# A change to a kernel

A Trainium2 kernel in raw Bass. Each change is traced through the code before it is run; then its result is given, and at the end why.

## The inputs

From the reference program:

~~~python
kernel_name = 'mk_gnn_resnorm_d1_gnn_r64_535133'
_drawn_inputs = setup_inputs
def setup_inputs(seed: int=0):
    np.random.seed(seed)
    _w = jnp.asarray
    def _rec_inputs():
        import jax
        import jax.numpy as jnp
        _gk = jax.random.key(seed)
        x = -0.0002117 + 1 * jax.random.normal(jax.random.fold_in(_gk, 1), (100000, 256), jnp.float32)
        src = jax.random.randint(jax.random.fold_in(_gk, 2), (25000,), 0, 100000, jnp.int32)
        dst = jax.random.randint(jax.random.fold_in(_gk, 3), (25000,), 0, 100000, jnp.int32)
        _o = jnp.argsort(dst, stable=True)
        src = src[_o]
        dst = dst[_o]
        return (x, src, dst)
    x, src, dst = _rec_inputs()
    def _L0_gnn_setup():
        import jax, jax.numpy as jnp
        import numpy as np
        N_NODES = 100000
        N_EDGES = 25000
        D_FEAT = 256
        HIDDEN = 256
        OUT = 256
        def _glorot(key, shape):
            fan_in, fan_out = shape
            lim = np.sqrt(6.0 / (fan_in + fan_out))
            return jax.random.uniform(key, shape, jnp.float32, -lim, lim)
        def _sage_conv(x, src, dst, W_l, b_l, W_r):
            msgs = x[src]
            agg = jax.ops.segment_sum(msgs, dst, num_segments=N_NODES)
            deg = jax.ops.segment_sum(jnp.ones((src.shape[0],), x.dtype), dst, num_segments=N_NODES)
            mean = agg / jnp.maximum(deg, 1.0)[:, None]
            return mean @ W_l + b_l + x @ W_r
        key = jax.random.key(seed)
        ks = jax.random.split(key, 8)
        x = jax.random.normal(ks[0], (N_NODES, D_FEAT), jnp.float32)
        edge_index = jax.random.randint(ks[1], (2, N_EDGES), 0, N_NODES, jnp.int64)
        return {'x': x, 'edge_index': edge_index, 'W1_l': _glorot(ks[2], (D_FEAT, HIDDEN)), 'b1': jnp.zeros((HIDDEN,), jnp.float32), 'W1_r': _glorot(ks[3], (D_FEAT, HIDDEN)), 'W2_l': _glorot(ks[4], (HIDDEN, HIDDEN)), 'b2': jnp.zeros((HIDDEN,), jnp.float32), 'W2_r': _glorot(ks[5], (HIDDEN, HIDDEN)), 'W3': _glorot(ks[6], (HIDDEN, OUT)), 'b3': jnp.zeros((OUT,), jnp.float32)}
    _L0_gnn_all = _L0_gnn_setup()
    _L0_gnn_in = {k: v for k, v in _L0_gnn_all.items() if k in ('W1_l', 'b1', 'W1_r', 'W2_l', 'b2', 'W2_r', 'W3', 'b3')}
    del _L0_gnn_all
    return {'x': x, 'src': src, 'dst': dst, 'L0_gnn_W1_l': _L0_gnn_in['W1_l'], 'L0_gnn_b1': _L0_gnn_in['b1'], 'L0_gnn_W1_r': _L0_gnn_in['W1_r'], 'L0_gnn_W2_l': _L0_gnn_in['W2_l'], 'L0_gnn_b2': _L0_gnn_in['b2'], 'L0_gnn_W2_r': _L0_gnn_in['W2_r'], 'L0_gnn_W3': _L0_gnn_in['W3'], 'L0_gnn_b3': _L0_gnn_in['b3']}
def setup_inputs(seed=0):
    import zlib
    import numpy as np
    out = dict(_drawn_inputs(seed))
    spreads = {'L0_gnn_b1': (0.0, 0.1), 'L0_gnn_b2': (0.0, 0.1), 'L0_gnn_b3': (0.0, 0.1)}
    factors = {}
    for name, (base, spread) in spreads.items():
        noise = np.random.default_rng([zlib.crc32(name.encode()), seed]).standard_normal(out[name].shape)
        drawn = base * np.exp(spread * noise) if base else spread * noise
        out[name] = jnp.asarray(drawn.astype(out[name].dtype))
    for name, factor in factors.items():
        out[name] = (out[name] * factor).astype(out[name].dtype)
    return out
~~~

## The kernel

This version passes the check below. Parts that the changes do not touch are left out, as marked.

~~~python
from contextlib import ExitStack
import concourse.bass as bass
from concourse import mybir
P = 128
S = 4
G = S * P
U = 4
EPS = 1e-5
FAR = 1 << 20
def build(nc, x, src, dst, W1_l, b1, W1_r, W2_l, b2, W2_r, W3, b3, out):
    f32, f32r, i32 = mybir.dt.float32, mybir.dt.float32r, mybir.dt.int32
    ALU, ACT = mybir.AluOpType, mybir.ActivationFunctionType
    N, D = x.shape
    E = src.shape[0]
    K = D // P
    NG = -(-N // G)
    NI = NG // U
    NE = -(-E // G)
    EP = NE * G
    NT = EP // P
    Q = EP // 256
    QF, QR = E // 256, E % 256
    assert NG == NI * U and NE == NI and NT == 2 * Q and N < FAR and QF == Q - 1 and D == 256
    HALF = NE
    MIDDLE = HALF // 2
    X1R, X2R, X3, X1L, X2L = range(5)
    with ExitStack() as ctx:
        def sb(name, shape, dt=f32):
            return ctx.enter_context(nc.sbuf_tensor(name, shape, dt))
        def pb(name):
            return ctx.enter_context(nc.psum_tensor(name, [P, K, G], f32))
        def sem(name):
            return ctx.enter_context(nc.semaphore(name))
        h_tab = nc.dram_tensor("h_tab", [2 * EP, D], f32, kind="Internal").ap()
        xdb_tab = nc.dram_tensor("xdb_tab", [EP, D], f32, kind="Internal").ap()
        slot_tab = nc.dram_tensor("slot_tab", [N, 1], i32, kind="Internal").ap()
        seg_tab = nc.dram_tensor("seg_tab", [NE, 2, G], f32, kind="Internal").ap()
        ident = sb("ident", [P, P])
        w_raw = sb("w_raw", [P, 5, K, D])
# ... lines 40 to 45 stand in the diff
        xb = sb("xb", [P, 2, S, D])
        xt_hi = sb("xt_hi", [P, 2, K, G], f32r)
        xt_lo = sb("xt_lo", [P, 2, K, G], f32r)
        h_full = sb("h_full", [P, 2, K, G])
        h_hi = sb("h_hi", [P, 2, K, G], f32r)
        h_lo = sb("h_lo", [P, 2, K, G], f32r)
        y = sb("y", [P, 2, S, D])
        o = sb("o", [P, 2, S, D])
        stats = sb("stats", [P, S, 6])
        mv = sb("mv", [P, 2, S, 2])
        sd = sb("sd", [P, 2, S])
# ... lines 57 to 63 stand in the diff
        run = sb("run", [P, K, G])
        mean = sb("mean", [P, K, G])
        mean_hi = sb("mean_hi", [P, K, G], f32r)
        mean_lo = sb("mean_lo", [P, K, G], f32r)
        src_h = sb("src_h", [P, S, D])
        dst_h = sb("dst_h", [P, S, D])
        xdb = sb("xdb", [P, S, D])
        idx = sb("idx", [P, 3, NT], i32)
        own = sb("own", [P, NT], i32)
        base = sb("base", [P, NT], i32)
        slots = sb("slots", [P, NT], i32)
        h_row = sb("h_row", [P, NT], i32)
# ... lines 76 to 78 left out
        ps_x, ps_h1, ps_h2, ps_y = pb("ps_x"), pb("ps_h1"), pb("ps_h2"), pb("ps_y")
        ps_h = [ps_h1, ps_h2]
        pre = h_full[:, :, :, :].rearrange("p a k g -> p (a k g)")
# ... lines 82 to 92 left out
        w_in, b_in, made, cleared, e_in = (sem(n) for n in ("w_in", "b_in", "made", "cleared", "e_in"))
        w_hi_ok, w_ok, prep, turned_pre, idx_ok = (sem(n) for n in ("w_hi_ok", "w_ok", "prep", "turned_pre", "idx_ok"))
        seg_out, fill_out = sem("seg_out"), sem("fill_out")
        x_in = [sem(f"x_in{u}") for u in range(U)]
        y_out = [sem(f"y_out{b}") for b in range(2)]
        xt_ps, xhi_ok, xlo_ok = sem("xt_ps"), sem("xhi_ok"), sem("xlo_ok")
        l_ps = [sem("l1_ps"), sem("l2_ps")]
        l3_ps = sem("l3_ps")
        hf_ok = [sem("h1f_ok"), sem("h2f_ok")]
        hhi_ok = [sem("h1hi_ok"), sem("h2hi_ok")]
        hlo_ok = [sem("h1lo_ok"), sem("h2lo_ok")]
        xb_ok, y_ok, stats_ok, mv_ok, sd_ok, rs_ok, nb_ok, o_ok = (sem(n) for n in (
            "xb_ok", "y_ok", "stats_ok", "mv_ok", "sd_ok", "rs_ok", "nb_ok", "o_ok"))
        xs_in, xd_in, seg_in = sem("xs_in"), sem("xd_in"), sem("seg_in")
        xs_ps, xd_ps, src_ps, dst_ps = sem("xs_ps"), sem("xd_ps"), sem("src_ps"), sem("dst_ps")
        xsf_ok, xdf_ok = sem("xsf_ok"), sem("xdf_ok")
        xshi_ok, xdhi_ok, mhi_ok = sem("xshi_ok"), sem("xdhi_ok"), sem("mhi_ok")
        run_ok, mean_ok, xs_ok, xd_ok, mlo_ok = (sem(n) for n in ("run_ok", "mean_ok", "xs_ok", "xd_ok", "mlo_ok"))
        src_ok, dst_ok, xdb_ok = sem("src_ok"), sem("dst_ok"), sem("xdb_ok")
        src_out, dst_out, xdb_out = sem("src_out"), sem("dst_out"), sem("xdb_out")
        stage_ok, tab_out, slot_in, slots_ok = (sem(n) for n in ("stage_ok", "tab_out", "slot_in", "slots_ok"))
        row_ok = sem("row_ok")
        c_hs_in = [sem(f"c_hs_in{b}") for b in range(2)]
        c_hd_in = [sem(f"c_hd_in{b}") for b in range(2)]
        c_xb_in = [sem(f"c_xb_in{b}") for b in range(2)]
        c_seg_in = [sem(f"c_seg_in{b}") for b in range(2)]
# ... lines 119 to 126 stand in the diff
            if not (isinstance(value, int) and value <= 0):
                eng.wait_ge(s, value)
        def rows(t, g):
            first = min(g * G, N - G) if isinstance(g, int) else g * G
            return t[bass.ds(first, G), :].rearrange("(p s) d -> p s d", s=S)
        def slots_of(t, j, start=0):
            first = j * G + start
            return t[bass.ds(first, G), :].rearrange("(s p) d -> p s d", p=P)
# ... lines 135 to 139 left out
        def edge_passes(eng, step):
            for j in range(5):
                step(j, j % 2, 2)
            with eng.Fori(0, (NE - 7) // 2) as m:
                step(m * 2 + 5, 1, 2)
                step(m * 2 + 6, 0, 2)
            step(NE - 2, 1, 1)
            step(NE - 1, 0, 0)
        def slot_use(j, parity, n=16):
# ... lines 149 to 155 stand in the diff
            for n, w in enumerate((W1_r, W2_r, W3, W1_l, W2_l)):
                sp.dma_start(w_raw[:, n], w.rearrange("(k p) n -> p k n", p=P)).then_inc(w_in, 16)
# ... lines 158 to 164 stand in the diff
            sp.dma_start(slot_tab.rearrange("(p c) a -> p (c a)", p=125), fill[0:125, :]).then_inc(fill_out, 16)
            sp.wait_ge(prep, PREP_RDEG)
            for h in range(2):
                sp.dma_start(seg_tab[:, 0, h * 256:(h + 1) * 256], same[h:Q:2, :]).then_inc(seg_out, 16)
                sp.dma_start(seg_tab[:, 1, h * 256:(h + 1) * 256], rdeg[h:Q:2, :]).then_inc(seg_out, 16)
            sp.wait_ge(seg_out, 64)
            def store(g, b):
                sp.wait_ge(o_ok, g + 1)
                sp.dma_start(rows(out, g), o[:, b]).then_inc(y_out[b], 16)
            def edge_store(i, u):
                if u == 0:
                    sp.wait_ge(xdb_ok, i + 1)
                    sp.dma_start(slots_of(xdb_tab, i), xdb[:, :, :]).then_inc(xdb_out, 16)
                if u == 2:
                    sp.wait_ge(src_ok, (i + 1) * K)
                    sp.dma_start(slots_of(h_tab, i, EP), src_h[:, :, :]).then_inc(src_out, 16)
                if u == 3:
                    sp.wait_ge(dst_ok, (i + 1) * K)
                    sp.dma_start(slots_of(h_tab, i), dst_h[:, :, :]).then_inc(dst_out, 16)
            def body(i, first, last):
                for u in range(U):
                    g = i * U + u
                    if not first:
                        sp.wait_ge(xt_ps, (g - U + 1) * K)
                        sp.wait_ge(xb_ok, g - U + 1)
                        sp.dma_start(xn[:, u], rows(x, g)).then_inc(x_in[u], 16)
                    if not first:
                        store(g - U, u % 2)
                        edge_store(i - 1, u)
                    if u == 1:
                        after(sp, mean_ok, i)
                        sp.dma_start(seg[:, :, :].rearrange("p a g -> p (a g)"),
                                     seg_tab[bass.ds(i, 1), :, :].rearrange("j a g -> j (a g)").to_broadcast([P, 2 * G]))\
                            .then_inc(seg_in, 16)
            passes(sp, body)
            for g in range(NG - U, NG):
                if g == NG - 1:
                    sp.wait_ge(y_out[(g - 1) % 2], 16 * (NG // 2))
                store(g, g % 2)
                edge_store(NE - 1, g % U)
            sp.wait_ge(dst_out, 16 * NE)
            sp.wait_ge(src_out, 16 * NE)
            sp.wait_ge(xdb_out, 16 * NE)
            sp.wait_ge(mean_ok, NI)
            sp.wait_ge(xb_ok, NG)
            sp.wait_ge(xt_ps, NG * K)
            sp.wait_ge(y_ok, NG * K)
            def load(j, b):
                after(sp, c_hd_ps, (j - 1) * K)
                sp.dma_start(xn[:, 2 + b], slots_of(h_tab, j)).then_inc(c_hd_in[b], 16)
                after(sp, c_mean_ok, j - 1)
                sp.dma_start(seg_of(b), seg_tab[bass.ds(j, 1), :, :].rearrange("j a g -> j (a g)").to_broadcast([P, 2 * G]))\
                    .then_inc(c_seg_in[b], 16)
            def load_x(j, b):
                after(sp, c_y_ok, (j - 1) * K)
                sp.dma_start(xb[:, b], slots_of(xdb_tab, j)).then_inc(c_xb_in[b], 16)
            load(0, 0)
            load(1, 1)
            load_x(0, 0)
            def step(j, b, left):
                if left > 1:
                    load(j + 2, b)
                if left:
                    load_x(j + 1, 1 - b)
            edge_passes(sp, step)
        @block.gpsimd
        def _(pool):
            staged = pool.alloc_register("staged")
            pool.reg_mov(staged, 1)
            def wait_staged():
                pool.wait_ge(stage_ok, pool.snap(staged, min_val=1, max_val=10 * NE))
# ... lines 236 to 244 left out
            nc.gpsimd.memset(run[:, :, :], 0.0).then_inc(cleared, 1)
# ... lines 246 to 248 left out
            nc.gpsimd.affine_select(out=ident[:, :], in_=ident[:, :], compare_op=ALU.not_equal, fill=1.0,
                                    base=0, pattern=[[-1, P]], channel_multiplier=1).then_inc(cleared, 1)
            nc.gpsimd.iota(own[:, :], [[P, NT]], base=0, channel_multiplier=1).then_inc(cleared, 1)
            nc.gpsimd.iota(base[:, :], [[P, NT]], base=EP, channel_multiplier=1).then_inc(cleared, 1)
# ... lines 253 to 259 stand in the diff
                if kind == 1:
                    after(pool, xdb_ok, i)
                nc.gpsimd.tensor_copy(e_stage[:, kind], idx[:, kind, bass.ds(i * S, S)]).then_inc(stage_ok, 1)
                wait_staged()
# ... lines 264 to 267 left out
            def note_slots(n):
                after(pool, tab_out, 16 * S * n)
# ... lines 270 to 276 left out
            def keep_slots(m):
                pool.wait_ge(slot_in, 16 * S * (m + 1))
                nc.gpsimd.tensor_copy(slots[:, bass.ds(m * S, S)], t_stage[:, 2]).then_inc(slots_ok, 1)
            def look_up(m):
                if isinstance(m, int) and m == 0:
                    pool.wait_ge(tab_out, 16 * S * NE)
# ... lines 283 to 296 left out
            def normalise(b):
                for s in range(S):
                    ins = nc.gpsimd.tensor_scalar(o[:, b, s], y[:, b, s], rs[:, b, s:s + 1], nb[:, b, s:s + 1], ALU.mult, ALU.add)
                ins.then_inc(o_ok, 1)
            def body(i, first, last, phase):
                for u in range(U):
# ... lines 303 to 305 left out
                    if not first:
                        pool.wait_ge(y_out[b], 8 * (g - 2 - b))
                    pool.wait_ge(x_in[u], 16 * (i + 1))
                    after(pool, y_ok, (g - 1) * K)
                    nc.gpsimd.tensor_tensor(xb[:, b], xn[:, u],
                                            b3_row[:, :].unsqueeze(1).to_broadcast([P, S, D]), ALU.add).then_inc(xb_ok, 1)
                    if not (first and u < 2):
                        normalise(b)
                    if u == 0:
                        pool.wait_ge(xd_in, 16 * S * (i + 1))
                        after(pool, xdb_out, 16 * i)
                        nc.gpsimd.tensor_tensor(xdb[:, :, :], xe[:, 1],
                                                b3_row[:, :].unsqueeze(1).to_broadcast([P, S, D]), ALU.add).then_inc(xdb_ok, 1)
# ... lines 319 to 328 left out
            with pool.Fori(1, MIDDLE) as i:
                body(i, False, False, 0)
            body(MIDDLE, False, False, 1)
            with pool.Fori(MIDDLE + 1, NI - 1) as i:
# ... lines 333 to 348 stand in the diff
                nc.gpsimd.tensor_copy(c_stage[:, b, 0], h_row[:, bass.ds(j * S, S)]).then_inc(stage_ok, 1)
                wait_staged()
                for s in range(S):
                    nc.gpsimd.indirect_dma_start(
                        out=xn[:, b, s], out_offset=None, in_=h_tab,
                        in_offset=bass.IndirectOffsetOnAxis(ap=c_stage[:, b, 0, s:s + 1], axis=0)).then_inc(c_hs_in[b], 16)
            def scatter(j, b):
                after(pool, c_out[b], 0 if isinstance(j, int) and j < 2 else slot_use(j - 2, b, 16 * S))
                nc.gpsimd.tensor_copy(c_stage[:, b, 1], idx[:, 2, bass.ds(j * S, S)]).then_inc(stage_ok, 1)
                wait_staged()
                pool.wait_ge(c_o_ok, pool.snap(scattered, min_val=1, max_val=NE))
                pool.reg_add(scattered, scattered, 1)
                for s in range(S):
                    nc.gpsimd.indirect_dma_start(
                        out=out, out_offset=bass.IndirectOffsetOnAxis(ap=c_stage[:, b, 1, s:s + 1], axis=0),
                        in_=o[:, b, s], in_offset=None, bounds_check=N - 1, oob_is_err=False).then_inc(c_out[b], 16)
            scattered = pool.alloc_register("scattered")
# ... lines 366 to 371 stand in the diff
                if not (isinstance(j, int) and j < 3):
                    scatter(j - 3, 1 - b)
                if not left:
# ... lines 375 to 379 left out
            pool.wait_ge(c_o_ok, pool.snap(scattered) - 1)
            pool.wait_ge(c_out[0], 16 * S * (NE // 2 + 1))
            pool.wait_ge(c_out[1], 16 * S * (NE // 2))
        @block.scalar
        def _(act):
# ... lines 385 to 391 left out
            act.dma_start(e_int[1:QF, 2], dst[255:FULL - 1].rearrange("(q j) -> q j", j=256)).then_inc(e_in, 16)
            act.dma_start(e_int[QF:Q, 2, 0:QR + 1], dst[FULL - 1:E].rearrange("(a j) -> a j", a=1)).then_inc(e_in, 16)
            act.dma_start(e_int[0:QF, 3], dst[1:FULL + 1].rearrange("(q j) -> q j", j=256)).then_inc(e_in, 16)
# ... lines 395 to 401 stand in the diff
                for k in range(K):
                    act.wait_ge(xt_ps, g * K + k + 1)
                    nc.scalar.copy(xt_hi[:, b, k], ps_x[:, k]).then_inc(xhi_ok, 1)
            def evac_h(g, n):
                for k in range(K):
                    act.wait_ge(l_ps[n], g * K + k + 1)
                    nc.scalar.activation(h_full[:, n, k], ps_h[n][:, k], ACT.Relu, bias=bias[:, n, k:k + 1]).then_inc(hf_ok[n], 1)
                    act.wait_ge(hf_ok[n], g * K + k + 1)
                    nc.scalar.copy(h_hi[:, n, k], h_full[:, n, k]).then_inc(hhi_ok[n], 1)
            def deviation(g, b):
                act.wait_ge(mv_ok, g + 1)
                nc.scalar.activation(sd[:, b], mv[:, b, :, 1], ACT.Sqrt, bias=eps[:, :]).then_inc(sd_ok, 1)
            def edges(i, u):
# ... lines 415 to 444 stand in the diff
                for u in range(U):
                    g = i * U + u
                    if first and u == 0:
                        evac_x(g, 0)
                    evac_h(g, 0)
                    edges(i, u)
                    if not (first and u < 2):
                        deviation(g - 2, u % 2)
                    if not (last and u == U - 1):
                        evac_x(g + 1, (u + 1) % 2)
                    evac_h(g, 1)
                    edge_parts(i, u)
                if last:
                    deviation(NG - 2, 0)
                    deviation(NG - 1, 1)
            passes(act, body)
# ... lines 461 to 473 stand in the diff
            def second(j, b):
                for k in range(K):
                    after(act, c_hlo_ok, (j - 1) * K + k + 1)
                    act.wait_ge(c_l2_ps, j * K + k + 1)
# ... lines 478 to 486 stand in the diff
                act.wait_ge(y_out[b], 16 * (NG // 2))
            front(0, 0)
            mean_high(0, 0)
# ... lines 490 to 502 stand in the diff
            done = [0]
            def link(ins):
                done[0] += 1
                ins.then_inc(prep, 1)
# ... lines 507 to 512 left out
            link(nc.vector.tensor_tensor_scan(count, same, ones[0:Q, :], 0.0, ALU.mult, ALU.add))
            link(nc.vector.tensor_tensor_scan(whole, same, ones[0:Q, :], 1.0, ALU.mult, ALU.mult))
# ... lines 515 to 519 left out
            link(nc.vector.tensor_tensor_scan(rows3[0:1, 2, 0:Q], rows3[0:1, 1, 0:Q], rows3[0:1, 0, 0:Q], 0.0, ALU.mult, ALU.add))
# ... lines 521 to 524 left out
            link(nc.vector.scalar_tensor_tensor(count, whole, rows3[0:Q, 1, 0:1], count, ALU.mult, ALU.add))
            link(nc.vector.reciprocal(rdeg[0:Q, :], count))
            assert done[0] == PREP_RDEG
            link(nc.vector.tensor_copy(e_idx[0:Q, 0], p_src))
            link(nc.vector.tensor_scalar(e_idx[0:Q, 1], p_dst, float(N - 1), None, ALU.min))
            link(nc.vector.tensor_scalar(p_prev, p_dst, float(-FAR), None, ALU.add))
# ... lines 531 to 543 stand in the diff
            assert done[0] + 1 == PREP_END
            def low_x(g, b):
                for k in range(K):
                    dve.wait_ge(xhi_ok, g * K + k + 1)
                    nc.vector.tensor_tensor(xt_lo[:, b, k], ps_x[:, k], xt_hi[:, b, k].bitcast(f32), ALU.subtract).then_inc(xlo_ok, 1)
            def low_h(g, n):
                for k in range(K):
                    dve.wait_ge(hhi_ok[n], g * K + k + 1)
                    nc.vector.tensor_tensor(h_lo[:, n, k], h_full[:, n, k], h_hi[:, n, k].bitcast(f32), ALU.subtract).then_inc(hlo_ok[n], 1)
            def residual(g, b, l3, y_s):
                for k in range(K):
                    dve.wait_ge(l3, g * K + k + 1)
                    nc.vector.tensor_tensor(y[:, b, 2 * k:2 * k + 2].rearrange("p s d -> p (s d)"), ps_y[:, k],
                                            xb[:, b, 2 * k:2 * k + 2].rearrange("p s d -> p (s d)"), ALU.add).then_inc(y_s, 1)
            def moments(g, b, y_s, stats_s, mv_s):
                dve.wait_ge(y_s, (g + 1) * K)
                for s in range(S):
                    ins = nc.vector.bn_stats(stats[:, s], y[:, b, s])
                ins.then_inc(stats_s, 1)
                dve.wait_ge(w_hi_ok, 1)
                dve.wait_ge(stats_s, g + 1)
                for s in range(S):
                    ins = nc.vector.bn_aggr(mv[:, b, s], stats[:, s])
                ins.then_inc(mv_s, 1)
            def factors(g, b, sd_s, rs_s, nb_s):
                dve.wait_ge(sd_s, g + 1)
                nc.vector.reciprocal(rs[:, b], sd[:, b]).then_inc(rs_s, 1)
                dve.wait_ge(rs_s, g + 1)
                nc.vector.scalar_tensor_tensor(nb[:, b], mv[:, b, :, 0], -1.0, rs[:, b], ALU.mult, ALU.mult).then_inc(nb_s, 1)
            def residual_rows(g, b):
                dve.wait_ge(xb_ok, g + 1)
                after(dve, o_ok, g - 1)
                residual(g, b, l3_ps, y_ok)
            def moments_rows(g, b):
# ... lines 578 to 598 stand in the diff
                for u in range(U):
                    g = i * U + u
                    if first and u == 0:
                        low_x(g, 0)
# ... lines 603 to 608 stand in the diff
                        residual_rows(g - 1, (u + 1) % 2)
                    low_h(g, 1)
                    if not (first and u == 0):
                        moments_rows(g - 1, (u + 1) % 2)
# ... lines 613 to 626 stand in the diff
                for k in range(K):
                    dve.wait_ge(c_hs_ok, j * K + k + 1)
                    dve.wait_ge(c_run_ok, j * K + k + 1)
                    nc.vector.tensor_tensor_scan(run[:, k], marks, h_full[:, 0, k], run[:, k, G - 1:G], ALU.mult, ALU.add)\
                        .then_inc(c_run_ok, 1)
                dve.wait_ge(c_run_ok, (j + 2) * K)
# ... lines 633 to 641 stand in the diff
            def residual_edges(j, b):
                dve.wait_ge(c_xb_in[b], slot_use(j, b))
# ... lines 644 to 673 stand in the diff
            pe.wait_ge(cleared, 8)
            pe.wait_ge(prep, PREP_ENDS)
            for n in range(2):
                ins = nc.tensor.transpose(ps_y[:, 0, n * P:(n + 1) * P], tr[:, n], ident[:, :])
            ins.then_inc(turned_pre, 1)
# ... lines 679 to 681 left out
            for c in range(6):
                ins = nc.tensor.transpose(ps_h1[:, c // S, c % S * P:(c % S + 1) * P], e_idx[:, c // 2, c % 2 * P:(c % 2 + 1) * P], ident[:, :])
            ins.then_inc(turned_pre, 1)
            pe.wait_ge(w_ok, 1)
            pe.wait_ge(idx_ok, 6)
            def turn(ps, rows_of, k):
                for s in range(S):
                    ins = nc.tensor.transpose(ps[:, k, s * P:(s + 1) * P], rows_of[:, s, k * P:(k + 1) * P], ident[:, :])
                return ins
            def columns(parts, ps, m):
                first = True
                for w, hi, lo in parts:
                    for k in range(K):
                        for wx, a in ((w_hi, hi), (w_lo, hi), (w_hi, lo)):
                            end = k == K - 1 and a is lo and w == parts[-1][0]
                            ins = nc.tensor.matmul(ps[:, m], wx[:, w, k, m * P:(m + 1) * P], a[:, k], start=first, stop=end)
                            first = False
                return ins
            def by_rows(parts, ps, s):
                first = True
                for w, hi, lo in parts:
                    for k in range(K):
                        for a, wx in ((hi, w_hi), (hi, w_lo), (lo, w_hi)):
                            end = k == K - 1 and a is lo and w == parts[-1][0]
                            ins = nc.tensor.matmul(ps[:, s // 2, s % 2 * D:(s % 2 + 1) * D], a[:, k, s * P:(s + 1) * P],
# ... lines 707 to 709 left out
            def turn_rows(i, u, g):
                pe.wait_ge(x_in[u], 16 * (i + 1))
                for k in range(K):
                    turn(ps_x, xn[:, u], k).then_inc(xt_ps, 1)
            def last_layer(g, b, low_ok, y_s, l3):
                pe.wait_ge(low_ok, (g + 1) * K)
                for s in range(S):
                    if s % 2 == 0:
                        after(pe, y_s, (g - 1) * K + s // 2 + 1)
                    ins = by_rows([(X3, h_hi[:, b], h_lo[:, b])], ps_y, s)
                    if s % 2:
                        ins.then_inc(l3, 1)
            def edges(i, u):
                xs, xd = (xe_hi[:, 0], xe_lo[:, 0]), (xe_hi[:, 1], xe_lo[:, 1])
                if u == 0:
                    pe.wait_ge(xs_in, 16 * S * (i + 1))
                    for k in range(K):
                        turn(ps_x, xe[:, 0], k).then_inc(xs_ps, 1)
                if u == 1:
                    pe.wait_ge(xd_in, 16 * S * (i + 1))
                    for k in range(K):
                        turn(ps_x, xe[:, 1], k).then_inc(xd_ps, 1)
                if u == 2:
                    pe.wait_ge(xs_ok, i + 1)
                    for s in range(S):
                        ins = by_rows([(X1R, *xs)], ps_x, s)
                        if s % 2:
                            ins.then_inc(src_ps, 1)
                if u == 3:
                    pe.wait_ge(mlo_ok, i + 1)
                    pe.wait_ge(xd_ok, i + 1)
                    for s in range(S):
                        ins = by_rows([(X1R, *xd), (X1L, mean_hi, mean_lo)], ps_x, s)
                        if s % 2:
                            ins.then_inc(dst_ps, 1)
            def ps_x_free(i, u):
                if u == 0:
                    pe.wait_ge(xsf_ok, (i + 1) * K)
                if u == 1:
                    pe.wait_ge(xdf_ok, (i + 1) * K)
                if u == 2:
                    pe.wait_ge(src_ok, (i + 1) * K)
                if u == 3:
                    pe.wait_ge(dst_ok, (i + 1) * K)
            def body(i, first, last):
                for u in range(U):
# ... lines 756 to 760 left out
                    for m in range(K):
                        columns([(X1R, xt_hi[:, u % 2], xt_lo[:, u % 2])], ps_h1, m).then_inc(l_ps[0], 1)
# ... lines 763 to 765 left out
                    if not (last and u == U - 1):
                        ps_x_free(i, u)
                        turn_rows(i + (u + 1) // U, (u + 1) % U, g + 1)
                    pe.wait_ge(hlo_ok[0], (g + 1) * K)
                    after(pe, hf_ok[1], g * K)
                    for m in range(K):
                        columns([(X2R, h_hi[:, 0], h_lo[:, 0])], ps_h2, m).then_inc(l_ps[1], 1)
                if last:
                    last_layer(NG - 1, 1, hlo_ok[1], y_ok, l3_ps)
            passes(pe, body)
            pe.wait_ge(dst_ok, NE * K)
            pe.wait_ge(hf_ok[1], NG * K)
            pe.wait_ge(y_ok, NG * K)
            def turn_edges(j, b):
                pe.wait_ge(c_hs_in[b], slot_use(j, b, 16 * S))
                after(pe, c_hs_ok, j * K)
# ... lines 782 to 788 stand in the diff
            def step(j, b, left):
                if left:
                    turn_edges(j + 1, 1 - b)
                pe.wait_ge(c_mlo_ok, j + 1)
                pe.wait_ge(c_hdlo_ok, (j + 1) * K)
                after(pe, c_hf_ok, j * K)
                for m in range(K):
                    columns([(X2R, xe_hi[:, b], xe_lo[:, b]), (X2L, xt_hi[:, b], xt_lo[:, b])], ps_h2, m).then_inc(c_l2_ps, 1)
                if not (isinstance(j, int) and j == 0):
                    last_layer(j - 1, 1 - b, c_hlo_ok, c_y_ok, c_l3_ps)
                if not left:
# ... lines 800 to 827 left out
~~~

## The check

Each version is built for the chip and then run in the instruction-level simulator with its race detector on. The run must end, and the outputs must be finite and agree with the reference within bounds. A version can fail by a data race, a semaphore race, a deadlock, NaN or inf, wrong values, a read of memory that it has not written, or a refusal by the build. The simulator fills memory that was never written with NaN and refuses most reads of bytes that still belong to an earlier tile.

## Change 1, to the kernel above

~~~diff
--- before.py
+++ after.py
@@ -40,6 +40,7 @@
         w_hi = sb("w_hi", [P, 5, K, D], f32r)
         w_lo = sb("w_lo", [P, 5, K, D], f32r)
         bias = sb("bias", [P, 2, K])
+        b1_row = sb("b1_row", [P, D])
         b3_row = sb("b3_row", [P, D])
         eps = sb("eps", [P, 1])
         xn = sb("xn", [P, U, S, D])
@@ -57,7 +58,7 @@
         rs = sb("rs", [P, 2, S])
         nb = sb("nb", [P, 2, S])
         xe = sb("xe", [P, 2, S, D])
-        xe_full = sb("xe_full", [P, K, G])
+        xe_full = sb("xe_full", [P, 2, K, G])
         xe_hi = sb("xe_hi", [P, 2, K, G], f32r)
         xe_lo = sb("xe_lo", [P, 2, K, G], f32r)
         seg = sb("seg", [P, 2, G])
@@ -119,8 +120,8 @@
         c_out = [sem(f"c_out{b}") for b in range(2)]
         c_hs_ps, c_hd_ps, c_l2_ps, c_l3_ps = (sem(n) for n in (
             "c_hs_ps", "c_hd_ps", "c_l2_ps", "c_l3_ps"))
-        c_hs_ok, c_hdf_ok, c_hdhi_ok, c_hdlo_ok, c_run_ok, c_mean_ok, c_mhi_ok, c_mlo_ok = (sem(n) for n in (
-            "c_hs_ok", "c_hdf_ok", "c_hdhi_ok", "c_hdlo_ok", "c_run_ok", "c_mean_ok", "c_mhi_ok", "c_mlo_ok"))
+        c_hs_ok, c_hdhi_ok, c_hdlo_ok, c_run_ok, c_mean_ok, c_mhi_ok, c_mlo_ok = (sem(n) for n in (
+            "c_hs_ok", "c_hdhi_ok", "c_hdlo_ok", "c_run_ok", "c_mean_ok", "c_mhi_ok", "c_mlo_ok"))
         c_hf_ok, c_hhi_ok, c_hlo_ok, c_y_ok, c_stats_ok, c_mv_ok, c_sd_ok, c_rs_ok, c_nb_ok, c_o_ok = (sem(n) for n in (
             "c_hf_ok", "c_hhi_ok", "c_hlo_ok", "c_y_ok", "c_stats_ok", "c_mv_ok", "c_sd_ok", "c_rs_ok", "c_nb_ok", "c_o_ok"))
         def after(eng, s, value):
@@ -149,7 +150,6 @@
             return n * ((j - parity) // 2 + 1) if isinstance(j, int) else (j - parity + 2) * (n // 2)
         def seg_of(b):
             return (seg[:, :, :].rearrange("p a g -> p (a g)"), src_h[:, :, :].rearrange("p s d -> p (s d)"))[b]
-        hd_full = dst_h[:, :, :].rearrange("p (k a) d -> p k (a d)", k=K)
         block = ctx.enter_context(nc.Block())
         @block.sync
         def _(sp):
@@ -158,7 +158,8 @@
             for n, b in enumerate((b1, b2)):
                 for k in range(K):
                     sp.dma_start(bias[:, n, k:k + 1], b[k * P:(k + 1) * P].rearrange("(p a) -> p a", a=1)).then_inc(b_in, 16)
-            sp.dma_start(b3_row[:, :], b3.rearrange("(a n) -> a n", a=1).to_broadcast([P, D])).then_inc(b_in, 16)
+            for row, b in ((b1_row, b1), (b3_row, b3)):
+                sp.dma_start(row[:, :], b.rearrange("(a n) -> a n", a=1).to_broadcast([P, D])).then_inc(b_in, 16)
             for u in range(U):
                 sp.dma_start(xn[:, u], rows(x, u)).then_inc(x_in[u], 16)
             sp.wait_ge(cleared, 4)
@@ -253,7 +254,7 @@
             pool.wait_ge(cleared, 10)
             pool.wait_ge(idx_ok, 6)
             pool.wait_ge(fill_out, 16)
-            pool.wait_ge(b_in, 80)
+            pool.wait_ge(b_in, 96)
             def gather(i, kind, ps, landed):
                 after(pool, landed, 16 * S * i)
                 after(pool, ps, i * K)
@@ -333,16 +334,15 @@
                 body(i, False, False, 2)
             body(NI - 1, False, True, 2)
             keep_slots(NE - 1)
-            for b in range(2):
-                pool.wait_ge(nb_ok, NG - 1 + b)
+            def normalise_last(g, b):
+                pool.wait_ge(nb_ok, g + 1)
                 pool.wait_ge(y_out[b], 16 * (NG // 2 - 1))
                 normalise(b)
+            normalise_last(NG - 2, 0)
             pool.wait_ge(row_ok, 1)
             pool.wait_ge(src_out, 16 * NE)
             pool.wait_ge(dst_out, 16 * NE)
             pool.wait_ge(xt_ps, NG * K)
-            for b in range(2):
-                pool.wait_ge(y_out[b], 16 * (NG // 2))
             def fetch(j, b):
                 after(pool, c_hs_in[b], 0 if isinstance(j, int) and j < 2 else slot_use(j - 2, b, 16 * S))
                 after(pool, c_hs_ps, (j - 1) * K)
@@ -366,6 +366,9 @@
             pool.reg_mov(scattered, 1)
             fetch(0, 0)
             fetch(1, 1)
+            normalise_last(NG - 1, 1)
+            for b in range(2):
+                pool.wait_ge(y_out[b], 16 * (NG // 2))
             def step(j, b, left):
                 if left > 1:
                     fetch(j + 2, b)
@@ -395,7 +398,7 @@
             act.dma_start(e_int[QF:Q, 3, 0:QR - 1], dst[FULL + 1:E].rearrange("(a j) -> a j", a=1)).then_inc(e_in, 16)
             act.wait_ge(w_in, 80)
             nc.scalar.copy(w_hi[:, :, :, :], w_raw[:, :, :, :]).then_inc(w_hi_ok, 1)
-            act.wait_ge(b_in, 80)
+            act.wait_ge(b_in, 96)
             act.wait_ge(cleared, 8)
             act.wait_ge(prep, PREP_END)
             def evac_x(g, b):
@@ -415,30 +418,22 @@
                 if u == 0:
                     for k in range(K):
                         act.wait_ge(xs_ps, i * K + k + 1)
-                        nc.scalar.copy(xe_full[:, k], ps_x[:, k]).then_inc(xsf_ok, 1)
+                        after(act, run_ok, i * K)
+                        after(act, xs_ok, i)
+                        nc.scalar.copy(xe_full[:, 0, k], ps_x[:, k]).then_inc(xsf_ok, 1)
                 if u == 1:
                     for k in range(K):
                         act.wait_ge(xd_ps, i * K + k + 1)
-                        act.wait_ge(xs_ok, i + 1)
-                        act.wait_ge(run_ok, (i + 1) * K)
-                        nc.scalar.copy(xe_full[:, k], ps_x[:, k]).then_inc(xdf_ok, 1)
-                if u == 2:
-                    for k in range(K):
-                        act.wait_ge(src_ps, i * K + k + 1)
-                        after(act, src_out, 16 * i)
-                        nc.scalar.copy(src_h[:, 2 * k:2 * k + 2].rearrange("p s d -> p (s d)"), ps_x[:, k]).then_inc(src_ok, 1)
-                if u == 3:
-                    for k in range(K):
-                        act.wait_ge(dst_ps, i * K + k + 1)
-                        after(act, dst_out, 16 * i)
-                        nc.scalar.copy(dst_h[:, 2 * k:2 * k + 2].rearrange("p s d -> p (s d)"), ps_x[:, k]).then_inc(dst_ok, 1)
+                        after(act, xd_ok, i)
+                        nc.scalar.copy(xe_full[:, 1, k], ps_x[:, k]).then_inc(xdf_ok, 1)
             def edge_parts(i, u):
                 if u == 0:
                     act.wait_ge(xsf_ok, (i + 1) * K)
-                    nc.scalar.copy(xe_hi[:, 0], xe_full[:, :, :]).then_inc(xshi_ok, 1)
+                    nc.scalar.copy(xe_hi[:, 0], xe_full[:, 0]).then_inc(xshi_ok, 1)
                 if u == 1:
                     act.wait_ge(xdf_ok, (i + 1) * K)
-                    nc.scalar.copy(xe_hi[:, 1], xe_full[:, :, :]).then_inc(xdhi_ok, 1)
+                    nc.scalar.copy(xe_hi[:, 1], xe_full[:, 1]).then_inc(xdhi_ok, 1)
+                if u == 2:
                     act.wait_ge(mean_ok, i + 1)
                     nc.scalar.copy(mean_hi[:, :, :], mean[:, :, :]).then_inc(mhi_ok, 1)
             def body(i, first, last):
@@ -461,13 +456,10 @@
             def front(j, b):
                 for k in range(K):
                     act.wait_ge(c_hs_ps, j * K + k + 1)
-                    nc.scalar.activation(h_full[:, 0, k], ps_x[:, k], ACT.Relu, bias=bias[:, 0, k:k + 1]).then_inc(c_hs_ok, 1)
+                    nc.scalar.activation(h_full[:, 0, k], ps_x[:, k], ACT.Relu).then_inc(c_hs_ok, 1)
                 for k in range(K):
                     act.wait_ge(c_hd_ps, j * K + k + 1)
-                    after(act, c_hdlo_ok, j * K)
-                    nc.scalar.activation(hd_full[:, k], ps_h1[:, k], ACT.Relu, bias=bias[:, 0, k:k + 1]).then_inc(c_hdf_ok, 1)
-                    act.wait_ge(c_hdf_ok, j * K + k + 1)
-                    nc.scalar.copy(xe_hi[:, b, k], hd_full[:, k]).then_inc(c_hdhi_ok, 1)
+                    nc.scalar.activation(xe_hi[:, b, k], ps_h1[:, k], ACT.Relu).then_inc(c_hdhi_ok, 1)
             def mean_high(j, b):
                 act.wait_ge(c_mean_ok, j + 1)
                 nc.scalar.copy(xt_hi[:, b], mean[:, :, :]).then_inc(c_mhi_ok, 1)
@@ -478,9 +470,15 @@
                     nc.scalar.activation(h_full[:, 1, k], ps_h2[:, k], ACT.Relu, bias=bias[:, 1, k:k + 1]).then_inc(c_hf_ok, 1)
                     act.wait_ge(c_hf_ok, j * K + k + 1)
                     nc.scalar.copy(h_hi[:, b, k], h_full[:, 1, k]).then_inc(c_hhi_ok, 1)
-            def tail(j, b):
+            def deviation_edges(j, b):
                 act.wait_ge(c_mv_ok, j + 1)
                 nc.scalar.activation(sd[:, b], mv[:, b, :, 1], ACT.Sqrt, bias=eps[:, :]).then_inc(c_sd_ok, 1)
+            def finish_edges(j, b):
+                after(act, c_out[b], 0 if isinstance(j, int) and j < 2 else slot_use(j - 2, b, 16 * S))
+                act.wait_ge(c_nb_ok, j + 1)
+                for s in range(S):
+                    ins = nc.scalar.activation(o[:, b, s], y[:, b, s], ACT.Identity, bias=nb[:, b, s:s + 1], scale=rs[:, b, s:s + 1])
+                ins.then_inc(c_o_ok, 1)
             act.wait_ge(dst_out, 16 * NE)
             act.wait_ge(o_ok, NG)
             for b in range(2):
@@ -490,13 +488,17 @@
             def step(j, b, left):
                 if left:
                     front(j + 1, 1 - b)
+                if not (isinstance(j, int) and j < 2):
+                    deviation_edges(j - 2, b)
+                if left:
                     mean_high(j + 1, 1 - b)
+                second(j, b)
                 if not (isinstance(j, int) and j < 2):
-                    tail(j - 2, b)
-                second(j, b)
+                    finish_edges(j - 2, b)
                 if not left:
-                    tail(j - 1, 1 - b)
-                    tail(j, b)
+                    for n, c in ((j - 1, 1 - b), (j, b)):
+                        deviation_edges(n, c)
+                        finish_edges(n, c)
             edge_passes(act, step)
         @block.vector
         def _(dve):
@@ -531,13 +533,13 @@
             link(nc.vector.tensor_tensor(p_next, p_prev, seg_last, ALU.mult))
             link(nc.vector.tensor_scalar(e_idx[0:Q, 2], p_next, float(FAR), None, ALU.add))
             assert done[0] == PREP_IDX
+            dve.wait_ge(w_hi_ok, 1)
+            nc.vector.tensor_tensor(w_lo[:, :, :, :], w_raw[:, :, :, :], w_hi[:, :, :, :].bitcast(f32), ALU.subtract).then_inc(w_ok, 1)
             dve.wait_ge(turned_pre, 3)
             for n in range(3):
                 for h in range(2):
                     c = (2 * n + h) * P
                     nc.vector.tensor_copy(idx[:, n, h:NT:2], ps_h1[:, c // G, c % G:c % G + Q]).then_inc(idx_ok, 1)
-            dve.wait_ge(w_hi_ok, 1)
-            nc.vector.tensor_tensor(w_lo[:, :, :, :], w_raw[:, :, :, :], w_hi[:, :, :, :].bitcast(f32), ALU.subtract).then_inc(w_ok, 1)
             dve.wait_ge(seg_out, 64)
             dve.wait_ge(fill_out, 16)
             nc.vector.memset(stats[:, :, :], 0.0).then_inc(prep, 1)
@@ -578,21 +580,35 @@
                 moments(g, b, y_ok, stats_ok, mv_ok)
             def factors_rows(g, b):
                 factors(g, b, sd_ok, rs_ok, nb_ok)
+            def edges(i, u):
+                if u == 2:
+                    after(dve, src_out, 16 * i)
+                    for k in range(K):
+                        dve.wait_ge(src_ps, i * K + k + 1)
+                        nc.vector.tensor_tensor(src_h[:, 2 * k:2 * k + 2], ps_x[:, k].rearrange("p (s d) -> p s d", s=2),
+                                                b1_row[:, :].unsqueeze(1).to_broadcast([P, 2, D]), ALU.add).then_inc(src_ok, 1)
+                if u == 3:
+                    after(dve, dst_out, 16 * i)
+                    for k in range(K):
+                        dve.wait_ge(dst_ps, i * K + k + 1)
+                        nc.vector.tensor_tensor(dst_h[:, 2 * k:2 * k + 2], ps_x[:, k].rearrange("p (s d) -> p s d", s=2),
+                                                b1_row[:, :].unsqueeze(1).to_broadcast([P, 2, D]), ALU.add).then_inc(dst_ok, 1)
             def edge_parts(i, u):
                 if u == 0:
                     dve.wait_ge(seg_in, 16 * (i + 1))
                     for k in range(K):
                         dve.wait_ge(xsf_ok, i * K + k + 1)
                         after(dve, run_ok, (i - 1) * K + k + 1)
-                        nc.vector.tensor_tensor_scan(run[:, k], seg[:, 0], xe_full[:, k], run[:, k, G - 1:G], ALU.mult, ALU.add)\
+                        nc.vector.tensor_tensor_scan(run[:, k], seg[:, 0], xe_full[:, 0, k], run[:, k, G - 1:G], ALU.mult, ALU.add)\
                             .then_inc(run_ok, 1)
+                if u == 1:
                     dve.wait_ge(xshi_ok, i + 1)
-                    nc.vector.tensor_tensor(xe_lo[:, 0], xe_full[:, :, :], xe_hi[:, 0].bitcast(f32), ALU.subtract).then_inc(xs_ok, 1)
+                    nc.vector.tensor_tensor(xe_lo[:, 0], xe_full[:, 0], xe_hi[:, 0].bitcast(f32), ALU.subtract).then_inc(xs_ok, 1)
                     dve.wait_ge(run_ok, (i + 1) * K)
                     nc.vector.tensor_tensor(mean[:, :, :], run[:, :, :], seg[:, 1:2].to_broadcast([P, K, G]), ALU.mult).then_inc(mean_ok, 1)
-                if u == 1:
+                if u == 2:
                     dve.wait_ge(xdhi_ok, i + 1)
-                    nc.vector.tensor_tensor(xe_lo[:, 1], xe_full[:, :, :], xe_hi[:, 1].bitcast(f32), ALU.subtract).then_inc(xd_ok, 1)
+                    nc.vector.tensor_tensor(xe_lo[:, 1], xe_full[:, 1], xe_hi[:, 1].bitcast(f32), ALU.subtract).then_inc(xd_ok, 1)
                     dve.wait_ge(mhi_ok, i + 1)
                     nc.vector.tensor_tensor(mean_lo[:, :, :], mean[:, :, :], mean_hi[:, :, :].bitcast(f32), ALU.subtract).then_inc(mlo_ok, 1)
             def body(i, first, last):
@@ -603,6 +619,7 @@
                     low_h(g, 0)
                     if not (first and u < 2):
                         factors_rows(g - 2, u % 2)
+                    edges(i, u)
                     if not (last and u == U - 1):
                         low_x(g + 1, (u + 1) % 2)
                     if not (first and u == 0):
@@ -613,14 +630,14 @@
                     edge_parts(i, u)
                 if last:
                     factors_rows(NG - 2, 0)
+                    dve.wait_ge(slots_ok, NE)
+                    nc.vector.tensor_tensor(h_row[:, :], slots[:, :], base[:, :], ALU.min).then_inc(row_ok, 1)
                     residual_rows(NG - 1, 1)
                     moments_rows(NG - 1, 1)
                     factors_rows(NG - 1, 1)
             passes(dve, body)
-            dve.wait_ge(slots_ok, NE)
-            nc.vector.tensor_tensor(h_row[:, :], slots[:, :], base[:, :], ALU.min).then_inc(row_ok, 1)
             dve.wait_ge(o_ok, NG)
-            nc.vector.memset(run[:, :, :], 0.0).then_inc(c_run_ok, K)
+            nc.vector.memset(run[:, :, G - 1:G], 0.0).then_inc(c_run_ok, K)
             def front(j, b):
                 dve.wait_ge(c_seg_in[b], slot_use(j, b))
                 marks, counts = seg_of(b)[:, 0:G], seg_of(b)[:, G:2 * G]
@@ -633,9 +650,11 @@
                 after(dve, c_mhi_ok, j)
                 nc.vector.tensor_tensor(mean[:, :, :], run[:, :, :], counts.unsqueeze(1).to_broadcast([P, K, G]), ALU.mult)\
                     .then_inc(c_mean_ok, 1)
+            def low_dst(j, b):
                 for k in range(K):
                     dve.wait_ge(c_hdhi_ok, j * K + k + 1)
-                    nc.vector.tensor_tensor(xe_lo[:, b, k], hd_full[:, k], xe_hi[:, b, k].bitcast(f32), ALU.subtract).then_inc(c_hdlo_ok, 1)
+                    nc.vector.scalar_tensor_tensor(xe_lo[:, b, k], ps_h1[:, k], 0.0, xe_hi[:, b, k].bitcast(f32), ALU.max, ALU.subtract)\
+                        .then_inc(c_hdlo_ok, 1)
             def mean_low(j, b):
                 dve.wait_ge(c_mhi_ok, j + 1)
                 nc.vector.tensor_tensor(xt_lo[:, b], mean[:, :, :], xt_hi[:, b].bitcast(f32), ALU.subtract).then_inc(c_mlo_ok, 1)
@@ -644,30 +663,28 @@
                 after(dve, c_o_ok, j - 1)
                 residual(j, b, c_l3_ps, c_y_ok)
                 moments(j, b, c_y_ok, c_stats_ok, c_mv_ok)
-            def finish_edges(j, b):
+            def factors_edges(j, b):
                 factors(j, b, c_sd_ok, c_rs_ok, c_nb_ok)
-                after(dve, c_out[b], 0 if isinstance(j, int) and j < 2 else slot_use(j - 2, b, 16 * S))
-                dve.wait_ge(c_nb_ok, j + 1)
-                for s in range(S):
-                    ins = nc.vector.tensor_scalar(o[:, b, s], y[:, b, s], rs[:, b, s:s + 1], nb[:, b, s:s + 1], ALU.mult, ALU.add)
-                ins.then_inc(c_o_ok, 1)
             front(0, 0)
+            low_dst(0, 0)
             mean_low(0, 0)
             def step(j, b, left):
                 if left:
                     front(j + 1, 1 - b)
+                if not (isinstance(j, int) and j < 2):
+                    factors_edges(j - 2, b)
+                if left:
+                    low_dst(j + 1, 1 - b)
                     mean_low(j + 1, 1 - b)
-                if not (isinstance(j, int) and j < 2):
-                    finish_edges(j - 2, b)
                 for k in range(K):
                     dve.wait_ge(c_hhi_ok, j * K + k + 1)
                     nc.vector.tensor_tensor(h_lo[:, b, k], h_full[:, 1, k], h_hi[:, b, k].bitcast(f32), ALU.subtract).then_inc(c_hlo_ok, 1)
                 if not (isinstance(j, int) and j == 0):
                     residual_edges(j - 1, 1 - b)
                 if not left:
-                    finish_edges(j - 1, 1 - b)
+                    factors_edges(j - 1, 1 - b)
                     residual_edges(j, b)
-                    finish_edges(j, b)
+                    factors_edges(j, b)
             edge_passes(dve, step)
         @block.tensor
         def _(pe):
@@ -782,7 +799,7 @@
                 for k in range(K):
                     turn(ps_x, xn[:, b], k).then_inc(c_hs_ps, 1)
                 pe.wait_ge(c_hd_in[b], slot_use(j, b))
-                after(pe, c_hdf_ok, j * K)
+                after(pe, c_hdlo_ok, j * K)
                 for k in range(K):
                     turn(ps_h1, xn[:, 2 + b], k).then_inc(c_hd_ps, 1)
             turn_edges(0, 0)
~~~

### Trace

1. The diff in order.
- `b1_row` [P,D] is new, and `xe_full` grows to [P,2,K,G].
- `c_hdf_ok` and `hd_full` go.
- SP loads `b1_row`, and the `b_in` waits become 96.
- Pool splits the last two normalisations into `normalise_last`. The second moves behind the `src_out`, `dst_out` and `xt_ps` waits and two fetches.
- ACT drops the src/dst evacuations, and its `edges` and `edge_parts` waits are reshuffled.
- ACT `front` drops the bias and writes `xe_hi` directly. ACT takes over `finish_edges`.
- DVE moves `w_lo` earlier, evacuates `ps_x` with `b1_row` added, shifts its `edge_parts`, moves `h_row` earlier, narrows a memset and adds `low_dst`.
- PE `turn_edges` waits on `c_hdlo_ok`.

2. Constants: N=100000 and G=512 give NG=196 and NI=49. E=25000 gives NE=49, EP=25088, NT=196 and Q=98. K=2.

3. Does 96 match `b_in`? There are four `bias` DMAs and two row DMAs, six times 16, which is 96. DVE reads `b1_row` with no wait of its own on `b_in`. It first passes `dve.wait_ge(xshi_ok, i + 1)`, and ACT produces that only after `act.wait_ge(b_in, 96)`, so the read is ordered.

4. Space: the additions are 1 KiB and 4 KiB per partition. The printed tensors sum to about 186,500 bytes against roughly 208 KiB usable, and the unprinted ones are a few small tensors as far as their uses show. No overflow is visible.

5. Does the row/edge loop still turn?
- At i=0, u=0, ACT copies `ps_x` to `xe_full[:,0]` and then to `xe_hi[:,0]`. DVE scans.
- At u=1, DVE writes `xe_lo[:,0]` (`xs_ok`=1) and `mean` (`mean_ok`=1). ACT writes `xe_full[:,1]` and `xe_hi[:,1]`.
- At u=2, PE needs `xs_ok`>=1, which was met one u earlier. It raises `src_ps`, and DVE `edges` raises `src_ok` to 2 before its `low_x(g + 1)`, so `ps_x_free` is met. DVE and ACT then make `xd_ok`, `mhi_ok` and `mlo_ok`.
- At u=3, PE finds `mlo_ok` and `xd_ok` at 1.
No cycle appears here.

6. Middle trip i=20: DVE `edges(20, 2)` waits for `src_out`>=320. SP issues that twentieth store in body 20 at u=2, after `store(78, 0)` with `o_ok`>=79. That needs `factors_rows(78)`, which DVE runs at g=80, before g=82. The wait is met.

7. Are the `xe_full` and `xe_hi` overwrites ordered? For `xe_full[:,0]` the readers are closed by `after(act, run_ok, i * K)` and `after(act, xs_ok, i)`. For `xe_hi[:,0]` the PE reader of trip i-1 precedes the `xs_ps` transposes of trip i. The Trainium skill's TensorE page says matmuls start and complete in program order, so `xs_ps` covers it.

8. The new `src_h` add reads one PSUM operand and one SBUF broadcast, on bank k of `ps_x`. PE signals `src_ps` after finishing that bank and waits for `src_ok` before reusing it. This is legal and ordered.

9. The moved `h_row`: DVE waits `slots_ok`>=49 before `residual_rows(195)`. Pool's `keep_slots(48)` follows body 48, whose last `after(pool, y_ok, (g - 1) * K)` needs 388, meaning tiles up to 193. DVE has supplied these. Parts of `look_up` are left out, but nothing printed makes it need tile 195's residual.

10. Now the end of Pool's row phase, counted by hand. `normalise` runs in every body slot except two (`if not (first and u < 2)`), so the bodies give `o_ok` = 196-2 = 194. `normalise_last(NG - 2, 0)` waits `nb_ok`>=195 and `y_out[0]`>=1552. The latter is 97 stores on buffer 0, the last being g=192. It then raises `o_ok` to 195.

11. Pool next waits `row_ok`>=1, `src_out`>=784 and then `dst_out`>=784. Who raises `dst_out` to 784? `edge_store(i - 1, u)` in the SP bodies covers i-1 = 0 to 47, which is 48 stores and 768. The 49th is in the tail loop:
`store(g, g % 2)` and then `edge_store(NE - 1, g % U)`.

12. The tail loop on SP:
- g=192 (u=0): `store` needs `o_ok`>=193, then the `xdb` store follows.
- g=193 (u=1): `store` needs 194, with no edge store.
- g=194 (u=2): `store` needs 195, which step 10 meets, and the `src_h` store brings `src_out` to 784.
- g=195 (u=3): `sp.wait_ge(y_out[0], 1568)` is met once g=194 lands. Then `store(195, 1)` executes `sp.wait_ge(o_ok, g + 1)`, which is 196. Only after that comes `edge_store(48, 3)`, which issues the last `dst_out` DMA.

13. Can `o_ok` reach 196 another way? Its only printed increment is in `normalise`, on Pool. The 196th is `normalise_last(NG - 1, 1)`, which stands after `pool.wait_ge(dst_out, 16 * NE)`, `pool.wait_ge(xt_ps, NG * K)`, `fetch(0, 0)` and `fetch(1, 1)`. Pool therefore holds at `dst_out`=768 wanting 784, while SP holds at `o_ok`=195 wanting 196. Each owns the increment that the other needs.
In the old order both `normalise` calls preceded the `dst_out` wait, so the loop was open. No hunk alters SP's tail.

14. Could timing avoid it? Both waits are unconditional and in program order on their queues, and the missing DMA is not issued before SP's wait. The cycle forms on every schedule. ACT (`dst_out`, `o_ok` 196) and DVE (`dve.wait_ge(o_ok, NG)`) stall behind it.

15. The remaining places, briefly.
- Moving the bias is sound algebra: both halves of `h_tab` now contain `b1`, and `front` applies only Relu.
- `scalar_tensor_tensor` with `ps_h1`, max 0 and subtract of `xe_hi` gives the same low part, and `ps_h1` is freed by `c_hdlo_ok`.
- `finish_edges` on ACT takes `rs` as scale and `nb` as bias, after `c_nb_ok`.
- The narrowed memset covers column G-1, the only part of `run` that the first scan reads as its initial value.
- `w_lo` moved ahead of the `idx` copies would matter only if prologue scratch shared its bytes. Lines 82 to 92 are left out, so this is not judged.

16. Weighing: the two-queue cycle between Pool's `dst_out` wait and SP's `o_ok` wait at tile 195 is certain and comes before the edge phase. No earlier fault was found in the printed lines. The forecast is that the run stops with SP, Pool, ACT and DVE waiting.

Verdict before the run: it deadlocks (chance of passing: 3 in 100).

### Result

The version deadlocked.

~~~text
DeadlockException: Deadlock detected!
simulate(): machine quiescent with 37 timeline(s) still parked — deadlock:
  core 0 I-1111: parked on SemWait { wait: SyncWait { sync_type: semaphore, id: 159, ant_name: Some("dst_out"), wait_mode: sem_ge_imm, wait_value: Some(784), wait_reg: None }, receive_overhead_ns: 8 }
  core 0 I-1950: parked on SemWait { wait: SyncWait { sync_type: semaphore, id: 159, ant_name: Some("dst_out"), wait_mode: sem_ge_imm, wait_value: Some(784), wait_reg: None }, receive_overhead_ns: 4 }
  core 0 I-243: parked on SemWait { wait: SyncWait { sync_type: semaphore, id: 137, ant_name: Some("o_ok"), wait_mode: sem_ge_imm, wait_value: Some(196), wait_reg: None }, receive_overhead_ns: 0 }
  core 0 I-2848: parked on SemWait { wait: SyncWait { sync_type: semaphore, id: 137, ant_name: Some("o_ok"), wait_mode: sem_ge_imm, wait_value: Some(196), wait_reg: None }, receive_overhead_ns: 11 }
  core 0 I-4409: parked on SemWait { wait: SyncWait { sync_type: semaphore, id: 166, ant_name: Some("c_hs_in0"), wait_mode: sem_ge_imm, wait_value: Some(64), wait_reg: None }, receive_overhead_ns: 29 }
[cut]
~~~

## Trying a fix

Step 13 found this fault. The cut message shows both sides: waits for `dst_out` at 784 and for `o_ok` at 196. SP must issue the last `edge_store` before waiting on `store(195, 1)`; reordering SP's tail keeps Pool's early fetches, which restoring Pool's order would lose.

~~~diff
--- before.py
+++ after.py
@@ -200,8 +200,8 @@
             passes(sp, body)
             for g in range(NG - U, NG):
+                edge_store(NE - 1, g % U)
                 if g == NG - 1:
                     sp.wait_ge(y_out[(g - 1) % 2], 16 * (NG // 2))
                 store(g, g % 2)
-                edge_store(NE - 1, g % U)
             sp.wait_ge(dst_out, 16 * NE)
             sp.wait_ge(src_out, 16 * NE)
~~~

The last `dst_out` DMA now needs only `dst_ok` at 98, which DVE gives in body 48 without `o_ok` at 196. All counts stay the same, and the wait between the overlapping output stores stays. `row_ok` follows `residual_rows(194)`, so the early fetches cannot overtake Pool's reads of `xn`. The edge phase has not run yet; its printed waits close, while aliases in lines left out remain the main risk. Chance of passing: 87 in 100.

The patched version passed the check.

The run confirms that the row phase now ends and that the edge phase, which the deadlock had hidden, passes too; the patched version was not run on a chip. The patch cures the fault. The forecast's "now needs only `dst_ok` at 98" is false: SP first passes `store(194, 0)`, which waits for `o_ok` at 195. In exchange `store(192, 0)` and `store(194, 0)` now queue behind `xdb_ok` and `src_ok`. No hunk was tested alone.

## Why change 1 failed

The rule comes from the code: two queues hang when each meets an unconditional wait before it issues the increment that the other needs. Before the change both final `normalise(b)` calls preceded Pool's wait for the last destination store, so SP's tail could put its row store first without harm.

A chip would hang too, since the Trainium skill's page on debugging hangs names unsatisfiable semaphore waits as a cause.

The trace in hindsight. The forecast was right, and steps 10 to 13 decided it.

Step 15 left `w_lo` against the prologue scratch unjudged, because those lines are left out. Step 9 rested partly on the unseen rest of `look_up`. The patched version keeps both moves and passes, so the check found no fault in them; neither was tested alone. The trace named no second fault, and the run of the patched version showed none.

To carry over. When a final step is moved behind a wait for another queue's last DMA, list what that queue must itself wait for before it issues that DMA. If it first needs the increment of the moved step, the two queues hang.
